# A change to a kernel

A Trainium2 kernel in Tile. Each change is traced through the code before it is run; then its result is given, and at the end why.

## The inputs

From the reference program:

~~~python
kernel_name = 'mk_seq_preln_d1_jaxref_r4_85541d'
_drawn_inputs = setup_inputs
def setup_inputs(seed: int=0):
    np.random.seed(seed)
    _w = jnp.asarray
    def _L0_attn_setup():
        import jax, jax.numpy as jnp
        import numpy as np
        B, T, D, H = (64, 128, 256, 256)
        key = jax.random.key(seed)
        k1, k2, k3 = jax.random.split(key, 3)
        scale = 0.02
        return {'x': jax.random.normal(k1, (B, T, D), dtype=jnp.float32), 'Wi': jax.random.normal(k2, (H, D), dtype=jnp.float32) * scale, 'bi': jnp.zeros((H,), dtype=jnp.float32), 'Wh': jax.random.normal(k3, (H, H), dtype=jnp.float32) * scale, 'bh': jnp.zeros((H,), dtype=jnp.float32)}
    _L0_attn_in = _L0_attn_setup()
    def _L0_ffn_setup():
        import jax, jax.numpy as jnp
        import numpy as np
        B, T, D = (4, 512, 256)
        H, DH, E, SEL = (8, 64, 5, 2)
        def _topk_mask(logits, k):
            _, idx = jax.lax.top_k(logits, k)
            return jnp.sum(jax.nn.one_hot(idx, logits.shape[-1], dtype=logits.dtype), axis=-2)
        key = jax.random.key(seed)
        ks = jax.random.split(key, 7)
        s = 0.02
        x = jax.random.normal(ks[0], (B, T, D), dtype=jnp.float32)
        Wq = jax.random.normal(ks[1], (D, H * DH), dtype=jnp.float32) * s
        Wk = jax.random.normal(ks[2], (D, H * DH), dtype=jnp.float32) * s
        Ws = jax.random.normal(ks[3], (D, H * E), dtype=jnp.float32) * s
        Wd = jax.random.normal(ks[4], (D, H * E), dtype=jnp.float32) * s
        Wv = jax.random.normal(ks[5], (E, D, DH), dtype=jnp.float32) * s
        Wo = jax.random.normal(ks[6], (E, DH, D), dtype=jnp.float32) * s
        return {'x': x, 'Wq': Wq, 'Wk': Wk, 'Ws': Ws, 'Wd': Wd, 'Wv': Wv, 'Wo': Wo}
    _L0_ffn_in = _L0_ffn_setup()
    _d = {'L0_attn_x': _L0_attn_in['x'], 'L0_attn_Wi': _L0_attn_in['Wi'], 'L0_attn_bi': _L0_attn_in['bi'], 'L0_attn_Wh': _L0_attn_in['Wh'], 'L0_attn_bh': _L0_attn_in['bh'], 'L0_ffn_Wq': _L0_ffn_in['Wq'], 'L0_ffn_Wk': _L0_ffn_in['Wk'], 'L0_ffn_Ws': _L0_ffn_in['Ws'], 'L0_ffn_Wd': _L0_ffn_in['Wd'], 'L0_ffn_Wv': _L0_ffn_in['Wv'], 'L0_ffn_Wo': _L0_ffn_in['Wo']}
    _x0 = _d['L0_attn_x']
    _d['L0_attn_x'] = jax.random.normal(jax.random.fold_in(jax.random.key(seed), 1), (2, 2048, 256), dtype=_x0.dtype)
    del _x0
    return _d
def setup_inputs(seed=0):
    import zlib
    import numpy as np
    out = dict(_drawn_inputs(seed))
    spreads = {'L0_attn_bi': (0.0, 0.1), 'L0_attn_bh': (0.0, 0.1)}
    factors = {'L0_ffn_Wq': 8.0,
     'L0_ffn_Wk': 8.0,
     'L0_ffn_Ws': 7.448,
     'L0_ffn_Wd': 5.795,
     'L0_ffn_Wv': 2.752,
     'L0_ffn_Wo': 2.773}
    for name, (base, spread) in spreads.items():
        noise = np.random.default_rng([zlib.crc32(name.encode()), seed]).standard_normal(out[name].shape)
        drawn = base * np.exp(spread * noise) if base else spread * noise
        out[name] = jnp.asarray(drawn.astype(out[name].dtype))
    for name, factor in factors.items():
        out[name] = (out[name] * factor).astype(out[name].dtype)
    return out
~~~

## The kernel

This version passes the check below. Parts that the changes do not touch are left out, as marked.

~~~python
from contextlib import ExitStack
import concourse.bass as bass
import concourse.tile as tile
from concourse import mybir
from concourse.masks import make_identity
from concourse._compat import with_exitstack
F32 = mybir.dt.float32
I32 = mybir.dt.int32
AF = mybir.ActivationFunctionType
ALU = mybir.AluOpType
AX = mybir.AxisListType
P = 128
EPS = 1e-5
PSUM = bass.MemoryType.PSUM
@with_exitstack
def pass_over(
    ctx: ExitStack,
    tc: tile.TileContext,
    x: bass.AP,
    WiT: bass.AP,
    bi: bass.AP,
    WhT: bass.AP,
# ... lines 23 to 27 left out
    Wv: bass.AP,
    Wo: bass.AP,
    out: bass.AP,
    again: bass.AP,
    slow: bool,
):
    nc = tc.nc
    tc_pool, mark = tc.tile_pool, "s" if slow else ""
    def tile_pool(name, **kw):
        return tc_pool(name=name + mark, **kw)
    B, T, D = x.shape
    E, _, DH = Wv.shape
    H = Wq.shape[1] // DH
    KC = D // P
    NCH = T // P
    NP = H // 2
    QB = 512
    NQ = T // QB
    QS = QB // P
    ED = E * DH
    HE = H * E
    SCALE = float(DH) ** -0.5
    const = ctx.enter_context(tile_pool(name="const", bufs=1))
    keep = ctx.enter_context(tile_pool(name="keep", bufs=1))
    early = ctx.enter_context(tile_pool(name="early", bufs=1))
    rw = ctx.enter_context(ExitStack())
    rconst = rw.enter_context(tile_pool(name="rconst", bufs=1))
    xt = []
    for c in range(NCH):
        t = rconst.tile([P, B, D], F32, tag=f"x{c}", name=f"x{c}")
        xt.append(t)
    dram = ctx.enter_context(tile_pool(name="dram", bufs=1, space=bass.MemoryType.DRAM))
    x1d = dram.tile([NCH, P, B, D], F32, name="x1d" + mark)
    yd = dram.tile([B, T // 512, P, 4, E, DH], F32, name="yd" + mark)
    xvd = dram.tile([B, NCH // 4, P, 4, DH, E], F32, name="xvd" + mark)
    def load_x(c):
        nc.sync.dma_start(
            out=xt[c], in_=x.rearrange("b (n s) d -> s n b d", s=NCH)[c]
        )
    load_x(0)
    wi = rconst.tile([P, KC, D], F32, name="wi")
    wh = rconst.tile([P, KC, D], F32, name="wh")
    bias = rconst.tile([P, 2, KC], F32, name="bias")
    bsum = rconst.tile([P, KC], F32, name="bsum")
# ... lines 72 to 76 left out
    ident = const.tile([P, P], F32, name="ident")
    make_identity(nc, ident)
    for c in range(1, NCH):
        load_x(c)
    wsd = const.tile([P, KC, 2 * HE], F32, name="wsd")
    nc.scalar.dma_start(out=wsd[:, :, 0:HE], in_=Ws.rearrange("(c p) g -> p c g", p=P))
    nc.scalar.dma_start(out=wsd[:, :, HE:], in_=Wd.rearrange("(c p) g -> p c g", p=P))
    wq = const.tile([P, KC, H * DH], F32, name="wq")
    wk = const.tile([P, KC, H * DH], F32, name="wk")
    wv = const.tile([P, KC, E, DH], F32, name="wv")
    wo = const.tile([P, (ED + P - 1) // P, D], F32, name="wo")
    nc.sync.dma_start(out=wq, in_=Wq.rearrange("(c p) h -> p c h", p=P))
    nc.sync.dma_start(out=wk, in_=Wk.rearrange("(c p) h -> p c h", p=P))
    for kc in range(KC):
        nc.sync.dma_start(
            out=wv[:, kc], in_=Wv[:, kc * P : (kc + 1) * P, :].rearrange("e p k -> p e k")
        )
    wo_rows = Wo.rearrange("e k d -> (e k) d")
    o_chunks = [(i, min(P, ED - i)) for i in range(0, ED, P)]
    nc.vector.memset(wo[:, len(o_chunks) - 1, :], 0.0)
    for i, (r0, n) in enumerate(o_chunks):
        nc.sync.dma_start(out=wo[0:n, i, :], in_=wo_rows[r0 : r0 + n, :])
    ones32 = const.tile([P, 32], F32, name="ones32")
    nc.vector.memset(ones32, 1.0)
    ramp = const.tile([P, E], F32, name="ramp")
    for e in range(E):
        nc.vector.memset(ramp[:, e : e + 1], float(e))
    xn2T = keep.tile([P, KC, B, T], F32, name="xn2T")
    gates_all = keep.tile([P, NCH, B, 2 * HE], F32, name="gates_all")
    ps_m = ctx.enter_context(tile_pool(name="ps_m", bufs=2, space=PSUM))
    def misc(shape, nm):
        return ps_m.tile(shape, F32, tag="m", name=nm)
    heads = [(b, h) for b in range(B) for h in range(H)]
    HC = NCH // 2
    k_of, q_of = {}, {}
    def keys(i, part):
        b, h = heads[i]
        if part == 0:
            k_of[i] = early.tile([P, HC, P], F32, tag="k", bufs=2, name=f"k{i}")
        pk = misc([P, HC // 2, P], f"pk{i}_{part}")
        c0 = part * HC
        xc = xn2T[:, :, b, :].rearrange("p k (c o n) -> p k c o n", o=2, n=P)
        for kc in range(KC):
            for o in range(2):
                for g in range(0, DH, 32):
                    at_col = o * DH + g
                    nc.tensor.matmul(
                        pk[at_col : at_col + 32],
                        lhsT=wk[:, kc, h * DH + g : h * DH + g + 32],
                        rhs=xc[:, kc, c0 // 2 : (c0 + HC) // 2, o, :],
                        start=kc == 0,
                        stop=kc == KC - 1,
                        tile_position=(0, at_col),
                    )
        nc.scalar.copy(k_of[i][:, c0 // 2 : (c0 + HC) // 2, :], pk)
    def queries(i, part):
        b, h = heads[i]
# ... lines 134 to 147 left out
        q = early.tile([P, QB], F32, tag="q", bufs=2, name=f"q{i}_{part}")
        qs = early.tile([P, QB], F32, tag="qs", bufs=2, name=f"qs{i}_{part}")
# ... lines 150 to 154 left out
    def stats(pool, mv, src, nm):
        st = pool.tile([P, 6], F32, tag="ln_st", name=f"st{nm}")
        nc.vector.bn_stats(st, src)
        nc.vector.bn_aggr(mv, st)
    def guess(pool, mv, n, nm):
        neg = pool.tile([P, n], F32, tag=f"ln_m{n}", name=f"m{nm}")
        nc.vector.tensor_scalar(neg, mv[:, :, 0], -1.0, None, ALU.mult)
        v = pool.tile([P, n], F32, tag=f"ln_v{n}", name=f"v{nm}")
        nc.vector.tensor_scalar(v, mv[:, :, 1], EPS, None, ALU.add)
        half = pool.tile([P, n], I32, tag=f"ln_i{n}", name=f"i{nm}")
        nc.vector.tensor_scalar(half, v.bitcast(I32), 1, None, ALU.logical_shift_right)
        y = pool.tile([P, n], I32, tag=f"ln_y{n}", name=f"y{nm}")
        nc.vector.tensor_scalar(y, half, -1.0, float(0x5F3759DF), ALU.mult, ALU.add)
        return neg, v, y.bitcast(F32)
    def newton(pool, v, y, n, steps, nm):
        for k in steps:
            a = pool.tile([P, n], F32, tag=f"ln_a{n}", name=f"a{nm}_{k}")
            nc.vector.scalar_tensor_tensor(a, y, -0.5, y, ALU.mult, ALU.mult)
            h = pool.tile([P, n], F32, tag=f"ln_h{n}", name=f"h{nm}_{k}")
            nc.vector.tensor_tensor(h, a, v, ALU.mult)
            z = pool.tile([P, n], F32, tag=f"ln_z{n}", name=f"z{nm}_{k}")
            nc.vector.scalar_tensor_tensor(z, h, 1.5, y, ALU.add, ALU.mult)
            y = z
        return y
    def scales(pool, mv, n, nm):
        neg, v, y = guess(pool, mv, n, nm)
        return neg, newton(pool, v, y, n, range(3), nm)
    def normalize(dst, src, neg, y, k, eng=nc.gpsimd):
        eng.tensor_scalar(
            dst, src, neg[:, k : k + 1], y[:, k : k + 1], ALU.add, ALU.mult
        )
    def choose(pool, b, c0, n, half, nm, logits):
# ... lines 187 to 190 left out
        rank = pool.tile([P, n, H, E], F32, tag="rank", bufs=1, name=f"rank{nm}")
# ... lines 192 to 195 left out
        if not half:
            sg = pool.tile([P, n, HE], F32, tag="sg", bufs=2, name=f"sg{nm}")
            nc.scalar.activation(sg, gl, AF.Tanh, scale=0.5)
        later = []
        for d in range(1, E):
            a = pool.tile([P, n, H, E - d], F32, tag=f"later{d}", bufs=1 + (1 < d < 4), name=f"lt{nm}_{d}")
            nc.vector.tensor_tensor(a, g0[:, :, :, d:E], g[:, :, :, 0 : E - d], ALU.is_gt)
            later.append(a)
        def count(d):
            lo, hi = rank[:, :, :, 0 : E - d], rank[:, :, :, d:E]
            nc.gpsimd.tensor_tensor(lo, lo, later[d - 1], ALU.add)
            nc.gpsimd.tensor_tensor(hi, hi, later[d - 1], ALU.subtract)
        def take():
            rank_ = rank.rearrange("p c h e -> p c (h e)")
            if half:
                nc.gpsimd.tensor_scalar(gl, rank_, 1.5, None, ALU.is_lt)
                return
            nc.gpsimd.tensor_scalar(sg, sg, 0.5, 0.5, ALU.mult, ALU.add)
            nc.gpsimd.tensor_scalar(rank_, rank_, 1.5, None, ALU.is_lt)
            nc.gpsimd.tensor_tensor(gl, rank_, sg, ALU.mult)
        return [lambda d=d: count(d) for d in range(1, E)] + [take]
    S = NCH
    NS = P
    NEWTON = 3
    rst = rw.enter_context(tile_pool(name="rst", bufs=1))
    xi = rst.tile([P, KC, S, B, NS], F32, name="xi")
    hs = rst.tile([P, KC, S, B, NS], F32, name="hs")
    ends = rst.tile([P, KC, B, NS + 1], F32, name="ends")
    ones = rst.tile([P, 1], F32, name="ones")
    nc.gpsimd.memset(ends, 0.0)
    nc.gpsimd.memset(ones, 1.0)
    with tile_pool(name="prep", bufs=3) as pp, tile_pool(
        name="lna", bufs=3
    ) as lnp, tile_pool(name="ps_xi", bufs=3, space=PSUM) as ps_xi, tile_pool(
        name="ps_t", bufs=3, space=PSUM
    ) as ps_t, tc.manual_schedule():
        norm_of, turned = {}, {}
        def measure(c0, n):
            mv = pp.tile([P, n * B, 2], F32, tag=f"mv{n}", name=f"mva{c0}")
            for c in range(c0, c0 + n):
                for b in range(B):
                    stats(lnp, mv[:, (c - c0) * B + b, :], xt[c][:, b, :], f"a{c}_{b}")
            neg, y = scales(lnp, mv, n * B, f"a{c0}")
            for c in range(c0, c0 + n):
                norm_of[c] = neg, y, (c - c0) * B
        def turn_in(c):
            neg, y, k = norm_of.pop(c)
            xn = pp.tile([P, B, D], F32, tag="xn", bufs=2, name=f"xn{c}")
            tp = ps_t.tile([P, KC, B, P], F32, tag="tp", name=f"tpa{c}")
            for b in range(B):
                normalize(xn[:, b, :], xt[c][:, b, :], neg, y, k + b)
                for kc in range(KC):
                    nc.tensor.transpose(tp[:, kc, b, :], xn[:, b, kc * P : (kc + 1) * P], ident)
            turned[c] = pp.tile([P, KC, B, P], F32, tag="xnT", bufs=2, name=f"xnT{c}")
            nc.scalar.copy(turned[c], tp)
        def project_in(c):
            xnT = turned.pop(c)
            for mc in range(KC):
                px = ps_xi.tile([P, B, P], F32, tag="px", name=f"px{c}_{mc}")
# ... lines 255 to 281 left out
    TOL = 4 * 2.0**-23
    GC = NCH // 2
    SKIP = 3
    sp = rw.enter_context(tile_pool(name="step", bufs=3))
    lnp = rw.enter_context(tile_pool(name="ln", bufs=2))
    ps_t = ctx.enter_context(ExitStack())
    pst = ps_t.enter_context(tile_pool(name="ps_tb", bufs=2, space=PSUM))
    mv2 = [sp.tile([P, GC, 2], F32, tag=f"mv{g}", bufs=1, name=f"mvb{g}") for g in range(2)]
    hv_of, root_of = {}, {}
    def step(nm, s, prev, h, ps_h):
        for b in range(B):
# ... lines 293 to 296 left out
            pre = sp.tile([P, KC, NS], F32, tag=f"pre{b}", name=f"pre{nm}_{s}_{b}")
            for mc in range(KC):
                ph = ps_h.tile([P, NS], F32, tag=f"ph{b}_{mc}", name=f"ph{nm}_{s}_{b}_{mc}")
# ... lines 300 to 309 left out
    def run(nm, from_zero, keep_states, ps_h, beside=None):
        prev = None if from_zero else (lambda kc, b: ends[:, kc, b, 0:NS])
        for s in range(SKIP if from_zero else 0, S):
# ... lines 313 to 316 left out
            else:
                h = sp.tile([P, KC, B, NS], F32, tag="h", name=f"h{nm}_{s}")
# ... lines 319 to 322 left out
    def turn_back(c, nm):
        tp = pst.tile([P, B, KC, P], F32, tag="tp", name=f"tpb{nm}{c}")
        for b in range(B):
            for kc in range(KC):
                nc.tensor.transpose(tp[:, b, kc, :], hs[:, kc, c, b, :], ident)
        hv_of[c] = sp.tile([P, B, D], F32, tag="hv", bufs=2, name=f"hv{nm}{c}")
        nc.scalar.copy(hv_of[c], tp.rearrange("p b c d -> p b (c d)"))
    def add_back(c, eng):
        eng.tensor_tensor(xt[c], xt[c], hv_of.pop(c), ALU.add)
        nc.sync.dma_start(out=x1d[c], in_=xt[c])
    def stats_back(c, nm):
        stats(lnp, mv2[c // GC][:, c % GC, :], xt[c][:, 0, :], f"b{nm}{c}")
    def roots(mv, n, nm, pool=lnp, split=False):
        ps = misc([P, 4, n], f"rt{nm}")
        m, v, z = ps[:, 0], ps[:, 1], (ps[:, 2], ps[:, 3])
        r = pool.tile([P, 6, n], F32, tag=f"root{n}", bufs=2 if pool is lnp else 1, name=f"root{nm}")
        half, a, i = r[:, 3], r[:, 4], r[:, 5].bitcast(I32)
# ... lines 340 to 365 left out
    def norm_back(c, nm, eng):
        neg, y, off = root_of[c // GC]
        xn = sp.tile([P, 2, D], F32, tag="xn2", bufs=GC // 2, name=f"xn2{nm}_{c}")
        for o in range(2):
            x1, k = xt[c + o][:, 0, :], c % GC + o
            if eng[o] is nc.scalar:
                nc.scalar.activation(
                    xn[:, o, :], x1, AF.Identity, bias=off[:, k : k + 1], scale=y[:, k : k + 1]
                )
            else:
                normalize(xn[:, o, :], x1, neg, y, k, eng[o])
        return xn
    def turn_norm(c, xn, nm):
        tp = pst.tile([P, KC, 2, P], F32, tag="tp", name=f"tpc{nm}{c}")
        for o in range(2):
            for kc in range(KC):
                nc.tensor.transpose(tp[:, kc, o, :], xn[:, o, kc * P : (kc + 1) * P], ident)
        nc.scalar.copy(
            xn2T[:, :, 0, c * P : (c + 2) * P], tp.rearrange("p k o n -> p k (o n)")
        )
# ... lines 386 to 406 left out
    def logits(c0):
        pg = pst.tile([P, B * D], F32, tag="tp", name=f"pgd{c0}")[:, : 4 * 2 * HE]
# ... lines 409 to 419 left out
    def compare():
        N = KC * B * NS
        off = sp.tile([P, KC, B, NS], F32, tag="off", bufs=1, name="off")
        nc.vector.tensor_tensor(off, hs[:, :, S - 1], ends[:, :, :, 1:], ALU.subtract)
        good = sp.tile([P, KC, B, NS], F32, tag="good", bufs=1, name="good")
        nc.vector.tensor_scalar(good, off, TOL, None, ALU.is_le)
        nc.vector.scalar_tensor_tensor(good, off, -TOL, good, ALU.is_ge, ALU.mult)
        count = sp.tile([P, 1], F32, tag="count", bufs=1, name="count")
        nc.vector.tensor_reduce(count, good.rearrange("p c b n -> p (c b n)"), AX.X, ALU.add)
        pc = misc([1, 1], "pc")
        nc.tensor.matmul(pc, lhsT=count, rhs=ones, start=True, stop=True)
        nc.vector.tensor_scalar(again, pc, float(P * N) - 0.5, None, ALU.is_lt)
    with tile_pool(name="ps_h", bufs=1, space=PSUM) as ps_h:
# ... lines 433 to 452 left out
    with tc.manual_schedule():
# ... lines 454 to 460 left out
        keys(0, 0)
        if not slow:
            compare()
        logits(4)
        for c in range(GC, S, 2):
            turn_norm(c, xn_of.pop(c), "d")
    ps_t.close()
    rw.close()
    U_T = NCH // 4
    LAG = U_T + 2
    RING = (LAG + 4, LAG + 3)
    big = ctx.enter_context(tile_pool(name="big", bufs=1))
    ap = ctx.enter_context(tile_pool(name="attn", bufs=2))
    four = ctx.enter_context(tile_pool(name="four", bufs=1))
    ps_o = ctx.enter_context(tile_pool(name="ps_o", bufs=1, space=PSUM))
    scores_only = ctx.enter_context(ExitStack())
    ps_s = scores_only.enter_context(tile_pool(name="ps_s", bufs=2, space=PSUM))
    units = [(i, n) for i in range(len(heads)) for n in range(NQ)]
    NT = len(units) * U_T
    v_of, xq_of, y_of = {}, {}, {}
    ring, m_of, mm_of, mx_of, top_of, o_of, den_of = {}, {}, {}, {}, {}, {}, {}
    def by_quarters(dst, b, c, w):
        for kc in range(KC):
            for g in range(0, P, 32):
                nc.tensor.matmul(
                    dst[g : g + 32],
                    lhsT=xn2T[:, kc, b, c * P + g : c * P + g + 32],
                    rhs=w[:, kc],
                    start=kc == 0,
                    stop=kc == KC - 1,
                    tile_position=(0, g),
                )
    def experts(b, c):
        pv = misc([P, E, DH], f"pv{b}_{c}")
        by_quarters(pv.rearrange("p e k -> p (e k)"), b, c, wv.rearrange("p c e k -> p c (e k)"))
        xw = ap.tile([P, DH, E], F32, tag="xw", bufs=2, name=f"xw{b}_{c}")
        nc.scalar.copy(xw, pv.rearrange("p e k -> p k e"))
        nc.sync.dma_start(out=xvd[b, c // 4, :, c % 4], in_=xw)
    def first_experts(c):
        part = c // 4
        if c % 4 == 0:
            tag = ("y", "y", "xq", "pro")[part]
            xq_of[0, part] = four.tile([P, 4, DH, E], F32, tag=tag, bufs=1 + (tag == "y"), name=f"xf{part}")
        xq = xq_of[0, part]
        pv = ps_o.tile([P, E, DH], F32, tag="d", name=f"pvf{c}") if c % 2 else misc([P, E, DH], f"pvf{c}")
        by_quarters(pv.rearrange("p e k -> p (e k)"), 0, c, wv.rearrange("p c e k -> p c (e k)"))
        nc.scalar.copy(xq[:, c % 4], pv.rearrange("p e k -> p k e"))
        if c % 4 == 3:
            nc.sync.dma_start(out=xvd[0, part], in_=xq)
    def fetch(i, part):
        xq = four.tile([P, 4, DH, E], F32, tag="xq", bufs=1, name=f"xq{i}_{part}")
        nc.sync.dma_start(out=xq, in_=xvd[heads[i][0], part])
        xq_of[i, part] = xq
    def mix(i, part):
        b, h = heads[i]
        if part == 0:
            v_of[i] = ap.tile([P, NCH, DH], F32, tag="v", name=f"v{i}")
        w = gates_all[:, 4 * part : 4 * part + 4, b, h * E : (h + 1) * E]
        wp = misc([P, 4, E], f"wp{i}_{part}")
        nc.vector.tensor_copy(wp, w)
        xq = xq_of[i, part]
        nc.vector.tensor_tensor(
            xq, xq, wp.unsqueeze(2).to_broadcast([P, 4, DH, E]), ALU.mult
        )
    def mix_sum(i, part):
        xq = xq_of.pop((i, part))
        nc.vector.tensor_reduce(v_of[i][:, 4 * part : 4 * part + 4, :], xq, AX.X, ALU.add)
    def scores(t):
        i, n = units[t // HC]
        c = t % HC
        ss = ps_s.tile([P, 2, QB], F32, tag="s", name=f"s{t}")
# ... lines 532 to 543 left out
    def stage(t, ss):
        p = ap.tile([P, 2, QB], F32, tag=f"p{t % 2}", bufs=RING[t % 2], name=f"p{t}")
        nc.scalar.copy(p, ss)
        ring[t] = p
    def largest(t, ss):
        u, c = t // HC, t % HC
        if c == 1:
            m_of[u] = ap.tile([P, 2, QB], F32, tag="mx", bufs=1, name=f"m{u}")
# ... lines 552 to 555 left out
        half = misc([P, QB], f"mh{u}")
        nc.vector.tensor_tensor(half, ss[:, 0, :], m[:, 0, :], ALU.max)
        nc.vector.tensor_tensor(m[:, 1, :], ss[:, 1, :], m[:, 1, :], ALU.max)
        mm_of[u] = ap.tile([P, QB], F32, tag="mm", bufs=1, name=f"mm{u}")
        nc.vector.tensor_tensor(mm_of[u], half, m[:, 1, :], ALU.max)
        m_of.pop(u)
    spare = {}
    def other(nm):
        return spare["pool"].tile([P, QB], F32, tag="z", name=nm)
    def turn_max(u):
        pm = misc([P, QS, P], f"pm{u}")
        mm = mm_of.pop(u)
        for s in range(QS):
            nc.tensor.transpose(pm[:, s, :], mm[:, s * P : (s + 1) * P], ident)
        mx_of[u] = (pm, ap.tile([P, QS], F32, tag="mq", name=f"mq{u}"))
    def reduce_max(u):
        pm, mq = mx_of[u]
        nc.vector.tensor_reduce(mq, pm, AX.X, ALU.max)
    def spread_max(u):
        _, mq = mx_of[u]
        if spare:
            pt = other(f"pt{u}_").rearrange("p (s q) -> p s q", q=P)
        else:
            pt = misc([P, QS, P], f"pt{u}")
        for s in range(QS):
            nc.tensor.transpose(pt[:, s, :], mq[:, s : s + 1].to_broadcast([P, P]), ident)
        pt = pt.rearrange("p s q -> p (s q)")
        if u in top_of:
            top_of[u] = (pt, top_of[u][1])
            return
        top_of[u] = (pt, ap.tile([P, QB], F32, tag="top", name=f"top{u}"))
        nc.scalar.copy(top_of[u][1], pt)
    def subtract(t, on_vector=False):
        u, c = t // HC, t % HC
        p = ring[t]
        on_vector |= c < 2
        eng, top = (nc.vector, top_of[u][0]) if on_vector else (nc.gpsimd, top_of[u][1])
        eng.tensor_tensor(p, p, top.unsqueeze(1).to_broadcast([P, 2, QB]), ALU.subtract)
    def exponential(t):
        nc.scalar.activation(ring[t], ring[t], AF.Exp)
    def products(t):
        u, c = t // HC, t % HC
        i, _ = units[u]
        if c == 0:
            o_of[u] = ps_o.tile([P, QB], F32, tag="o", name=f"o{u}")
        for o in range(2):
            for g in range(0, DH, 32):
                at_col = o * DH + g
                nc.tensor.matmul(
                    o_of[u][at_col : at_col + 32, :],
                    lhsT=v_of[i][:, 2 * c + o, g : g + 32],
                    rhs=ring[t][:, o, :],
                    start=c == 0,
                    stop=c == HC - 1,
                    tile_position=(0, at_col),
                )
    def fold(t):
        nc.gpsimd.dma_start(out=ring[t], in_=ring.pop(t + 1), accum_op=ALU.add)
    def sums(t, t1, first, last):
        u = t // HC
        if first:
            den_of[u] = ps_o.tile([P, QB], F32, tag="d", name=f"d{u}")
        for g in range(4):
            nc.tensor.matmul(
                den_of[u][32 * g : 32 * (g + 1), :],
                lhsT=ones32,
                rhs=ring[(t, t1)[g // 2]][:, g % 2, :],
                start=first,
                stop=last,
                tile_position=(0, 32 * g),
            )
        ring.pop(t)
        ring.pop(t1)
    def take(u):
        o = o_of.pop(u)
        os = ap.tile([P, QB], F32, tag="os", bufs=1, name=f"os{u}")
        nc.scalar.copy(os[0:DH, :], o[0:DH, :])
        nc.vector.tensor_tensor(os[0:DH, :], o[DH:P, :], os[0:DH, :], ALU.add)
        o_of["s", u] = os
    def take_sums(u):
        d, os = den_of.pop(u), o_of["s", u]
        nc.scalar.copy(os[DH:P, :], d[DH:P, :])
        nc.vector.tensor_tensor(os[DH:P, :], d[0:DH, :], os[DH:P, :], ALU.add)
    def weigh(u):
        i, n = units[u]
        b, h = heads[i]
        os = o_of.pop(("s", u))
        po = misc([P, QS, P], f"po{u}")
        for s in range(QS):
            nc.tensor.transpose(po[:, s, :], os[:, s * P : (s + 1) * P], ident)
        den = ap.tile([P, QS], F32, tag="den", name=f"den{u}")
        nc.vector.tensor_reduce(
            den, po.rearrange("p s (g r) -> p s g r", r=32)[:, :, 2:4, 0], AX.X, ALU.add
        )
        rec = po[:, :, DH + 1 : DH + 2]
        nc.vector.reciprocal(rec, den.unsqueeze(2))
        mask = gates_all[:, n * QS : (n + 1) * QS, b, HE + h * E : HE + (h + 1) * E]
        mr = ap.tile([P, QS, E], F32, tag="mr", name=f"mr{u}")
        nc.vector.tensor_tensor(mr, rec.to_broadcast([P, QS, E]), mask, ALU.mult)
        return po, mr
    def masked(dst, po, mr, s, n):
        nc.vector.tensor_tensor(
            dst,
            po[:, s : s + n, 0:DH].unsqueeze(2).to_broadcast([P, n, E, DH]),
            mr[:, s : s + n].unsqueeze(3).to_broadcast([P, n, E, DH]),
            ALU.mult,
        )
    def close(u):
        i, n = units[u]
        b, h = heads[i]
        po, mr = weigh(u)
        pr = four.tile([P, QS, E, DH], F32, tag="pro", bufs=1, name=f"pro{u}")
        masked(pr, po, mr, 0, QS)
        o_of["p", u] = pr
    def fetch_y(u):
        i, n = units[u]
        b, _ = heads[i]
        y_of[b, n] = four.tile([P, QS, E, DH], F32, tag="y", bufs=2, name=f"y{b}_{n}")
        nc.sync.dma_start(out=y_of[b, n], in_=yd[b, n])
    def close_last(u, outs):
        i, n = units[u]
        b, _ = heads[i]
        po, mr = weigh(u)
        y = y_of[b, n]
        pr = four.tile([P, QS, E, DH], F32, tag="pro", bufs=1, name=f"pro{u}")
        def ready(s):
            masked(pr[:, s : s + 1], po, mr, s, 1)
            nc.vector.tensor_tensor(y[:, s], y[:, s], pr[:, s], ALU.add)
        ready(0)
        project_out(*outs[0])
        ready(1)
        project_out(*outs[1], True)
        for s in range(QS):
            turn_out(*outs[2 + s])
            if s + 2 < QS:
                ready(s + 2)
            if s:
                project_out(*outs[1 + s], s % 2 == 0)
        project_out(*outs[-1], True)
    def gather(u):
        i, n = units[u]
        b, h = heads[i]
        pr = o_of.pop(("p", u))
        if h == 0:
            nc.sync.dma_start(out=yd[b, n], in_=pr)
        elif h < H - 1:
            nc.gpsimd.dma_start(out=yd[b, n], in_=pr, accum_op=ALU.add)
        else:
            y = y_of[b, n]
            nc.gpsimd.tensor_tensor(y, y, pr, ALU.add)
    yT_of = {"n": 0}
    yT_all = [big.tile([P, len(o_chunks), P], F32, name=f"yT{k}") for k in range(2)]
    for yT in yT_all:
        nc.gpsimd.memset(yT[:, len(o_chunks) - 1, :], 0.0)
    def turn_out(b, c):
        yf = y_of[b, c // QS][:, c % QS].rearrange("p e k -> p (e k)")
        py = other(f"py{b}_{c}")[:, : len(o_chunks) * P] if spare else misc([P, len(o_chunks) * P], f"py{b}_{c}")
        py = py.rearrange("p (k n) -> p k n", n=P)
        for k, (r0, m) in enumerate(o_chunks):
            nc.tensor.transpose(py[0:m, k, :], yf[:, r0 : r0 + m], ident)
        yT = yT_all[yT_of["n"] % 2]
        yT_of["n"] += 1
        full = sum(m == P for _, m in o_chunks)
        nc.scalar.copy(yT[:, 0:full, :], py[:, 0:full, :])
        for k, (r0, m) in enumerate(o_chunks):
            if m < P:
                nc.scalar.copy(yT[0:m, k, :], py[0:m, k, :])
        z = yT_of.pop(("z", b, c), None)
        if z is None:
            z = ap.tile([P, D], F32, tag="z", bufs=3, name=f"z{b}_{c}")
            nc.sync.dma_start(out=z, in_=x1d[c, :, b, :])
        yT_of[b, c] = (yT, z)
    def load_z(b, n):
        z = ap.tile([P, QS, D], F32, tag="p1", bufs=RING[1], name=f"zz{b}_{n}")
        nc.sync.dma_start(out=z, in_=x1d[n * QS : (n + 1) * QS, :, b, :].rearrange("c p d -> p c d"))
        for s in range(QS):
            yT_of["z", b, n * QS + s] = z[:, s, :]
    def project_out(b, c, at_end=False):
        yT, z = yT_of.pop((b, c))
        pz = other(f"pz{b}_{c}")[:, :D] if at_end else misc([P, D], f"pz{b}_{c}")
        for k, (r0, m) in enumerate(o_chunks):
            for g in range(0, P, 32):
                nc.tensor.matmul(
                    pz[g : g + 32],
                    lhsT=yT[:, k, g : g + 32],
                    rhs=wo[:, k, :],
                    start=k == 0,
                    stop=k == len(o_chunks) - 1,
                    tile_position=(0, g),
                )
        nc.vector.tensor_tensor(z, pz, z, ALU.add)
        nc.sync.dma_start(out=out[b].rearrange("(n s) d -> s n d", s=NCH)[c], in_=z)
    late = {}
    def load_late(b, c):
        late["x", c] = ap.tile([P, D], F32, tag="xl", name=f"xl{b}_{c}_{len(late)}")
        nc.sync.dma_start(out=late["x", c], in_=x1d[c, :, b, :])
    def stats_late(b, c):
        if c == 0:
            late["mv"] = ap.tile([P, NCH, 2], F32, tag="mvl", bufs=1, name=f"mvl{b}")
        stats(ap, late["mv"][:, c, :], late["x", c], f"l{b}_{c}")
    def scales_late(b, part):
        if part == 0:
            late["r"] = roots(late["mv"], NCH, f"l{b}", ap, True)
            next(late["r"])
            next(late["r"])
        else:
            *_, late["s"] = late["r"]
    def normalize_late(b, c):
        normalize(late["x", c], late["x", c], *late["s"][:2], c)
    def turn_late(b, c):
        tp = misc([P, KC, P], f"tpl{b}_{c}")
        for kc in range(KC):
            nc.tensor.transpose(tp[:, kc, :], late["x", c][:, kc * P : (kc + 1) * P], ident)
        nc.scalar.copy(xn2T[:, :, b, c * P : (c + 1) * P], tp)
    def logits_late(b, c):
        pg = misc([P, 2 * HE], f"pgl{b}_{c}")
        by_quarters(pg, b, c, wsd)
        nc.scalar.copy(gates_all[:, c, b, :], pg)
    def logits_first(c0):
        pg = misc([P, 4, 2 * HE], f"pgf{c0}")
        for c in range(c0, c0 + 4):
            for kc in range(KC):
                nc.tensor.matmul(
                    pg[:, c - c0, :],
                    lhsT=xn2T[:, kc, 0, c * P : (c + 1) * P],
                    rhs=wsd[:, kc, :],
                    start=kc == 0,
                    stop=kc == KC - 1,
                )
        nc.scalar.copy(gates_all[:, c0 : c0 + 4, 0, :], pg)
    def gates(b, part, half, at_once):
        logits = misc([P, HC, HE], f"lg{b}_{part}_{half}")
        todo = choose(ap, b, part * HC, HC, half, f"{b}_{part}_{half}", logits)
        for f in todo if at_once else ():
            f()
        late["c"] = [] if at_once else todo
    def gates_go_on():
        late["c"].pop(0)()
    before, between, first_behind, behind = {}, {}, {}, {}
    def at(table, T, f, *a):
        table.setdefault(T, []).append(lambda: f(*a))
    H_T = NQ * U_T
# ... lines 798 to 804 left out
    for i, (b, h) in enumerate(heads):
# ... lines 806 to 815 left out
        for part in range(4):
            if i == 0:
                at(behind, (3, 5, 6, 7)[part], mix, i, part)
                at(behind, (3, 5, 6, 7)[part], mix_sum, i, part)
            else:
                T = T0 + U_T * (part - 2) + 2
                at(behind, T - 2, fetch, i, part)
                at(behind, T, mix, i, part)
                at(before, T + 1, mix_sum, i, part)
        if h == H - 3 and b + 1 < B:
            for c in range(NCH):
                T = T0 + c // 2 * U_T + 1
                at(before if c % 2 else behind, T + c % 2, experts, b + 1, c)
    for b in range(1, B):
        T0 = (b - 1) * H * H_T + 2 * LAG + 3
        for c in range(NCH):
            T = T0 + c // 2 * U_T
            at(behind, T - 2 + c % 2, load_late, b, c)
            at(between, T + c % 2, stats_late, b, c)
        T0 += NCH // 2 * U_T
        for part in range(2):
            at(behind, T0 + 3, scales_late, b, part)
            T0 += U_T
        for c in range(NCH):
            T = T0 + c // 2 * U_T + c % 2
            at(behind, T - 2, load_late, b, c)
            at(behind, T, normalize_late, b, c)
            at(behind, T + 2, turn_late, b, c)
            at(behind if c % 2 else before, T + 3, logits_late, b, c)
        T0 += 2 * NCH + U_T
        for part in range(2):
            for half in range(2):
                at(behind, T0, gates, b, part, half, False)
                for k in range(E):
                    at(behind, T0 + 1 + k, gates_go_on)
                T0 += 2 * U_T
        assert T0 <= b * H * H_T
    for u, (i, n) in enumerate(units):
        b, h = heads[i]
        T1 = (u + 1) * U_T
        if T1 < NT:
            at(first_behind, T1, spread_max, u)
        outs = [(b, n * QS + s) for s in range(QS)]
        if T1 + LAG < NT and h == H - 1:
            at(behind, T1 + LAG, fetch_y, u)
        if T1 + LAG + 1 < NT - 1:
            at(behind, T1 + LAG + 1, take_sums, u)
            at(behind, T1 + LAG + 2, close, u)
            at(behind, T1 + LAG + 3 + (h < H - 1), gather, u)
        if h == H - 1 and n < NQ - 3:
            T = T1 + LAG + 4
            for o, t, p in zip(outs, (0, 1, 3, 3), (1, 2, 3, 4)):
                if T + t < NT:
                    at(before if o[1] % QS == 2 else behind, T + t, turn_out, *o)
                if T + p < NT:
                    at(behind if o[1] % QS == 2 else before, T + p, project_out, *o)
        if h == H - 1 and b < B - 1 and n >= NQ - 3:
            T = T1 + LAG + 4
            for o, t, p in zip(outs, (0, 1, 3, 3), (1, 2, 3, 4)):
                at(before if o[1] % QS == 2 else behind, T + t, turn_out, *o)
                at(behind if o[1] % QS == 2 else before, T + p, project_out, *o)
    def drain():
        w, v, u = len(units) - 3, len(units) - 2, len(units) - 1
        tv, tu = HC * v, HC * u
        outs = [(B - 1, c) for c in range(NCH)]
        turned, projected = 2, 1
        def turn(n=1):
            nonlocal turned
            for _ in range(n):
                turn_out(*outs[turned])
                turned += 1
        def project(n=1):
            nonlocal projected
            for _ in range(n):
                project_out(*outs[projected])
                projected += 1
        load_z(B - 1, NQ - 3)
        load_z(B - 1, NQ - 2)
        spread_max(v)
        turn_max(u)
        subtract(tv + 6, True)
        subtract(tv + 7)
        reduce_max(u)
        take_sums(w)
        exponential(tv + 5)
        project()
# ... lines 902 to 907 left out
        exponential(tv + 7)
        subtract(tu, True)
        close(w)
        gather(w)
        turn()
        exponential(tu)
        subtract(tu + 1, True)
        exponential(tu + 1)
        subtract(tu + 7)
        subtract(tu + 2, True)
        products(tv + 6)
        products(tv + 7)
        fold(tv + 6)
        turn()
        fetch_y(v)
        project()
        load_z(B - 1, NQ - 1)
        take(v)
        sums(tv, tv + 2, True, False)
        exponential(tu + 2)
        subtract(tu + 3, True)
        exponential(tu + 3)
        subtract(tu + 4, True)
        project()
        products(tu)
        products(tu + 1)
        turn()
        fold(tu)
        subtract(tu + 5, True)
        exponential(tu + 4)
        turn()
        project()
        products(tu + 2)
        products(tu + 3)
        fold(tu + 2)
        sums(tv + 4, tv + 6, False, True)
        take_sums(v)
        exponential(tu + 5)
        subtract(tu + 6, True)
        turn()
        project()
        exponential(tu + 6)
# ... lines 950 to 952 left out
        turn()
        fetch_y(u)
        project()
# ... lines 956 to 960 left out
        project()
        sums(tu, tu + 2, True, False)
        sums(tu + 4, tu + 5, False, False)
        sums(tu + 6, tu + 7, False, True)
        take_sums(u)
        turn()
        turn()
        project()
        turn()
        project()
        turn()
        close_last(u, outs[-QS - 2 :])
    with tc.manual_schedule():
        for T in range(NT):
            new = (2 * T, 2 * T + 1)
            sub = [t for t in (2 * (T - LAG + 1), 2 * (T - LAG + 1) + 1) if 0 <= t < 2 * NT]
            old = [t for t in (2 * (T - LAG), 2 * (T - LAG) + 1) if 0 <= t < 2 * NT]
            u_old = (T - LAG) // U_T - 1
            done = (T - LAG) % U_T == 0 and 0 <= u_old < len(units)
            fresh = sub and sub[0] % HC == 0
            if done:
                take(u_old)
# ... lines 983 to 986 left out
            if T % U_T == 0:
                stage(new[1], ss[1])
                if T > 0:
                    turn_max(T // U_T - 1)
                    reduce_max(T // U_T - 1)
                for f in between.pop(T, []):
                    f()
                largest(new[1], ss[1])
            else:
                for f in between.pop(T, []):
                    f()
                largest(new[1], ss[1])
# ... lines 999 to 1003 left out
            if fresh:
                subtract(sub[1])
            k = T - LAG
            first = T % U_T == 0
            if first and k > 0:
# ... lines 1009 to 1028 left out
        spare["pool"] = ctx.enter_context(tile_pool(name="ps_z", bufs=4, space=PSUM))
        drain()
@with_exitstack
def rnn_then_switchhead_kernel(ctx: ExitStack, tc: tile.TileContext, *args):
    nc = tc.nc
    flags = ctx.enter_context(tc.tile_pool(name="flags", bufs=1))
    again = flags.tile([1, 1], I32, name="again")
    pass_over(tc, *args, again, False)
    flag = nc.values_load(again[0:1, 0:1], min_val=0, max_val=1)
    with tc.If(flag > 0):
        pass_over(tc, *args, again, True)
# ... lines 1040 to 1051 left out
):
# ... lines 1053 to 1070 left out
    for name, a in ins.items():
        a = np.ascontiguousarray(a)
        arrays[f"in_{name}"] = a
        args.append(
            nc.dram_tensor(f"in_{name}", a.shape, mybir.dt.from_np(a.dtype), kind="ExternalInput").ap()
        )
    o = nc.dram_tensor("out_0", tuple(L0_attn_x.shape), F32, kind="ExternalOutput").ap()
# ... lines 1078 to 1082 left out
~~~

## The check

Each version is built for the chip and then run in the instruction-level simulator with its race detector on. The run must end, and the outputs must be finite and agree with the reference within bounds. A version can fail by a data race, a semaphore race, a deadlock, NaN or inf, wrong values, a read of memory that it has not written, or a refusal by the build. The simulator fills memory that was never written with NaN and refuses most reads of bytes that still belong to an earlier tile. Tile gives a tile its slot at its first write; tiles of one tag take their slots in the order in which the code first writes them, while other ready work may be reordered; a deadlock over slots is found when the kernel is built.

## Change 1, to the kernel above

~~~diff
--- before.py
+++ after.py
@@ -58,7 +58,7 @@
         xt.append(t)
     dram = ctx.enter_context(tile_pool(name="dram", bufs=1, space=bass.MemoryType.DRAM))
     x1d = dram.tile([NCH, P, B, D], F32, name="x1d" + mark)
-    yd = dram.tile([B, T // 512, P, 4, E, DH], F32, name="yd" + mark)
+    yd = dram.tile([B, T // 512, P, E, 4, DH], F32, name="yd" + mark)
     xvd = dram.tile([B, NCH // 4, P, 4, DH, E], F32, name="xvd" + mark)
     def load_x(c):
         nc.sync.dma_start(
@@ -84,18 +84,15 @@
     wq = const.tile([P, KC, H * DH], F32, name="wq")
     wk = const.tile([P, KC, H * DH], F32, name="wk")
     wv = const.tile([P, KC, E, DH], F32, name="wv")
-    wo = const.tile([P, (ED + P - 1) // P, D], F32, name="wo")
+    wo = const.tile([P, E, D], F32, name="wo")
     nc.sync.dma_start(out=wq, in_=Wq.rearrange("(c p) h -> p c h", p=P))
     nc.sync.dma_start(out=wk, in_=Wk.rearrange("(c p) h -> p c h", p=P))
     for kc in range(KC):
         nc.sync.dma_start(
             out=wv[:, kc], in_=Wv[:, kc * P : (kc + 1) * P, :].rearrange("e p k -> p e k")
         )
-    wo_rows = Wo.rearrange("e k d -> (e k) d")
-    o_chunks = [(i, min(P, ED - i)) for i in range(0, ED, P)]
-    nc.vector.memset(wo[:, len(o_chunks) - 1, :], 0.0)
-    for i, (r0, n) in enumerate(o_chunks):
-        nc.sync.dma_start(out=wo[0:n, i, :], in_=wo_rows[r0 : r0 + n, :])
+    for p0 in range(0, P, DH):
+        nc.sync.dma_start(out=wo[p0 : p0 + DH], in_=Wo.rearrange("e k d -> k e d"))
     ones32 = const.tile([P, 32], F32, name="ones32")
     nc.vector.memset(ones32, 1.0)
     ramp = const.tile([P, E], F32, name="ramp")
@@ -493,7 +490,7 @@
     def experts(b, c):
         pv = misc([P, E, DH], f"pv{b}_{c}")
         by_quarters(pv.rearrange("p e k -> p (e k)"), b, c, wv.rearrange("p c e k -> p c (e k)"))
-        xw = ap.tile([P, DH, E], F32, tag="xw", bufs=2, name=f"xw{b}_{c}")
+        xw = ap.tile([P, DH, E], F32, tag="w", bufs=4, name=f"xw{b}_{c}")
         nc.scalar.copy(xw, pv.rearrange("p e k -> p k e"))
         nc.sync.dma_start(out=xvd[b, c // 4, :, c % 4], in_=xw)
     def first_experts(c):
@@ -656,42 +653,38 @@
     def masked(dst, po, mr, s, n):
         nc.vector.tensor_tensor(
             dst,
-            po[:, s : s + n, 0:DH].unsqueeze(2).to_broadcast([P, n, E, DH]),
-            mr[:, s : s + n].unsqueeze(3).to_broadcast([P, n, E, DH]),
+            po[:, s : s + n, 0:DH].unsqueeze(1).to_broadcast([P, E, n, DH]),
+            mr[:, s : s + n].rearrange("p s e -> p e s").unsqueeze(3).to_broadcast([P, E, n, DH]),
             ALU.mult,
         )
     def close(u):
         i, n = units[u]
         b, h = heads[i]
         po, mr = weigh(u)
-        pr = four.tile([P, QS, E, DH], F32, tag="pro", bufs=1, name=f"pro{u}")
+        pr = four.tile([P, E, QS, DH], F32, tag="pro", bufs=1, name=f"pro{u}")
         masked(pr, po, mr, 0, QS)
         o_of["p", u] = pr
     def fetch_y(u):
         i, n = units[u]
         b, _ = heads[i]
-        y_of[b, n] = four.tile([P, QS, E, DH], F32, tag="y", bufs=2, name=f"y{b}_{n}")
+        y_of[b, n] = four.tile([P, E, QS, DH], F32, tag="y", bufs=2, name=f"y{b}_{n}")
         nc.sync.dma_start(out=y_of[b, n], in_=yd[b, n])
     def close_last(u, outs):
         i, n = units[u]
         b, _ = heads[i]
         po, mr = weigh(u)
         y = y_of[b, n]
-        pr = four.tile([P, QS, E, DH], F32, tag="pro", bufs=1, name=f"pro{u}")
+        pr = four.tile([P, E, QS, DH], F32, tag="pro", bufs=1, name=f"pro{u}")
         def ready(s):
-            masked(pr[:, s : s + 1], po, mr, s, 1)
-            nc.vector.tensor_tensor(y[:, s], y[:, s], pr[:, s], ALU.add)
+            masked(pr[:, :, s : s + 2], po, mr, s, 2)
+            nc.vector.tensor_tensor(y[:, :, s : s + 2], y[:, :, s : s + 2], pr[:, :, s : s + 2], ALU.add)
         ready(0)
         project_out(*outs[0])
-        ready(1)
+        turn_out(*outs[1])
+        ready(2)
         project_out(*outs[1], True)
-        for s in range(QS):
-            turn_out(*outs[2 + s])
-            if s + 2 < QS:
-                ready(s + 2)
-            if s:
-                project_out(*outs[1 + s], s % 2 == 0)
-        project_out(*outs[-1], True)
+        turn_out(*outs[2])
+        project_out(*outs[2], True)
     def gather(u):
         i, n = units[u]
         b, h = heads[i]
@@ -704,50 +697,62 @@
             y = y_of[b, n]
             nc.gpsimd.tensor_tensor(y, y, pr, ALU.add)
     yT_of = {"n": 0}
-    yT_all = [big.tile([P, len(o_chunks), P], F32, name=f"yT{k}") for k in range(2)]
-    for yT in yT_all:
-        nc.gpsimd.memset(yT[:, len(o_chunks) - 1, :], 0.0)
+    yT_one = big.tile([P, E, P], F32, name="yT")
     def turn_out(b, c):
-        yf = y_of[b, c // QS][:, c % QS].rearrange("p e k -> p (e k)")
-        py = other(f"py{b}_{c}")[:, : len(o_chunks) * P] if spare else misc([P, len(o_chunks) * P], f"py{b}_{c}")
-        py = py.rearrange("p (k n) -> p k n", n=P)
-        for k, (r0, m) in enumerate(o_chunks):
-            nc.tensor.transpose(py[0:m, k, :], yf[:, r0 : r0 + m], ident)
-        yT = yT_all[yT_of["n"] % 2]
+        y = y_of[b, c // QS]
         yT_of["n"] += 1
-        full = sum(m == P for _, m in o_chunks)
-        nc.scalar.copy(yT[:, 0:full, :], py[:, 0:full, :])
-        for k, (r0, m) in enumerate(o_chunks):
-            if m < P:
-                nc.scalar.copy(yT[0:m, k, :], py[0:m, k, :])
-        z = yT_of.pop(("z", b, c), None)
-        if z is None:
-            z = ap.tile([P, D], F32, tag="z", bufs=3, name=f"z{b}_{c}")
-            nc.sync.dma_start(out=z, in_=x1d[c, :, b, :])
-        yT_of[b, c] = (yT, z)
+        yT = yT_one
+        if spare:
+            yT = ap.tile([P, 2, QB], F32, tag="p0", bufs=RING[0], name=f"yT{b}_{c}")
+            yT = yT.rearrange("p o q -> p (o q)")[:, : E * P].rearrange("p (e n) -> p e n", n=P)
+        for e0, e1 in ((0, E // 2 + 1), (E // 2 + 1, E)):
+            nm = f"py{b}_{c}_{e0}"
+            py = (other(nm) if spare else misc([P, QB], nm))[:, : (e1 - e0) * P]
+            py = py.rearrange("p (e n) -> p e n", n=P)
+            for e in range(e0, e1):
+                nc.tensor.transpose(
+                    py[:, e - e0, :],
+                    y[:, e, c % QS : c % QS + 2, :].rearrange("p s k -> p (s k)"),
+                    ident,
+                )
+            nc.scalar.copy(yT[:, e0:e1, :], py)
+        for o in range(2):
+            if ("z", b, c + o) not in yT_of:
+                load_z1(b, c + o)
+        yT_of[b, c] = yT
+    def load_z1(b, c):
+        yT_of["z", b, c] = ap.tile([P, D], F32, tag="w", bufs=4, name=f"z{b}_{c}")
+        nc.sync.dma_start(out=yT_of["z", b, c], in_=x1d[c, :, b, :])
     def load_z(b, n):
         z = ap.tile([P, QS, D], F32, tag="p1", bufs=RING[1], name=f"zz{b}_{n}")
         nc.sync.dma_start(out=z, in_=x1d[n * QS : (n + 1) * QS, :, b, :].rearrange("c p d -> p c d"))
         for s in range(QS):
             yT_of["z", b, n * QS + s] = z[:, s, :]
     def project_out(b, c, at_end=False):
-        yT, z = yT_of.pop((b, c))
-        pz = other(f"pz{b}_{c}")[:, :D] if at_end else misc([P, D], f"pz{b}_{c}")
-        for k, (r0, m) in enumerate(o_chunks):
-            for g in range(0, P, 32):
-                nc.tensor.matmul(
-                    pz[g : g + 32],
-                    lhsT=yT[:, k, g : g + 32],
-                    rhs=wo[:, k, :],
-                    start=k == 0,
-                    stop=k == len(o_chunks) - 1,
-                    tile_position=(0, g),
-                )
-        nc.vector.tensor_tensor(z, pz, z, ALU.add)
-        nc.sync.dma_start(out=out[b].rearrange("(n s) d -> s n d", s=NCH)[c], in_=z)
+        yT = yT_of.pop((b, c))
+        pzs = []
+        for o in range(2):
+            nm = f"pz{b}_{c + o}"
+            pzs.append(other(nm)[:, :D] if at_end else misc([P, D], nm))
+        for e in range(E):
+            for o, pz in enumerate(pzs):
+                half = slice(o * DH, (o + 1) * DH)
+                for g in range(0, P, 32):
+                    nc.tensor.matmul(
+                        pz[g : g + 32],
+                        lhsT=yT[half, e, g : g + 32],
+                        rhs=wo[half, e, :],
+                        start=e == 0,
+                        stop=e == E - 1,
+                        tile_position=(o * DH, g),
+                    )
+        for o, pz in enumerate(pzs):
+            z = yT_of.pop(("z", b, c + o))
+            nc.vector.tensor_tensor(z, pz, z, ALU.add)
+            nc.sync.dma_start(out=out[b].rearrange("(n s) d -> s n d", s=NCH)[c + o], in_=z)
     late = {}
     def load_late(b, c):
-        late["x", c] = ap.tile([P, D], F32, tag="xl", name=f"xl{b}_{c}_{len(late)}")
+        late["x", c] = ap.tile([P, D], F32, tag="w", bufs=4, name=f"xl{b}_{c}_{len(late)}")
         nc.sync.dma_start(out=late["x", c], in_=x1d[c, :, b, :])
     def stats_late(b, c):
         if c == 0:
@@ -850,47 +855,40 @@
                     at(behind, T0 + 1 + k, gates_go_on)
                 T0 += 2 * U_T
         assert T0 <= b * H * H_T
+    PLACES = [(0, (behind, 0), (before, 1)), (2, (behind, 1), (behind, 3))]
     for u, (i, n) in enumerate(units):
         b, h = heads[i]
         T1 = (u + 1) * U_T
         if T1 < NT:
             at(first_behind, T1, spread_max, u)
-        outs = [(b, n * QS + s) for s in range(QS)]
         if T1 + LAG < NT and h == H - 1:
             at(behind, T1 + LAG, fetch_y, u)
         if T1 + LAG + 1 < NT - 1:
             at(behind, T1 + LAG + 1, take_sums, u)
             at(behind, T1 + LAG + 2, close, u)
             at(behind, T1 + LAG + 3 + (h < H - 1), gather, u)
-        if h == H - 1 and n < NQ - 3:
+        if h == H - 1 and (n < NQ - 3 or b < B - 1):
             T = T1 + LAG + 4
-            for o, t, p in zip(outs, (0, 1, 3, 3), (1, 2, 3, 4)):
-                if T + t < NT:
-                    at(before if o[1] % QS == 2 else behind, T + t, turn_out, *o)
-                if T + p < NT:
-                    at(behind if o[1] % QS == 2 else before, T + p, project_out, *o)
-        if h == H - 1 and b < B - 1 and n >= NQ - 3:
-            T = T1 + LAG + 4
-            for o, t, p in zip(outs, (0, 1, 3, 3), (1, 2, 3, 4)):
-                at(before if o[1] % QS == 2 else behind, T + t, turn_out, *o)
-                at(behind if o[1] % QS == 2 else before, T + p, project_out, *o)
+            for o, (tab, t), (tab1, t1) in PLACES:
+                if T + max(t, t1) < NT:
+                    at(tab, T + t, turn_out, b, n * QS + o)
+                    at(tab1, T + t1, project_out, b, n * QS + o)
     def drain():
         w, v, u = len(units) - 3, len(units) - 2, len(units) - 1
         tv, tu = HC * v, HC * u
-        outs = [(B - 1, c) for c in range(NCH)]
-        turned, projected = 2, 1
-        def turn(n=1):
+        outs = [(B - 1, c) for c in range(0, NCH, 2)]
+        turned, projected = 1, 1
+        def turn():
             nonlocal turned
-            for _ in range(n):
-                turn_out(*outs[turned])
-                turned += 1
-        def project(n=1):
+            turn_out(*outs[turned])
+            turned += 1
+        def project():
             nonlocal projected
-            for _ in range(n):
-                project_out(*outs[projected])
-                projected += 1
+            project_out(*outs[projected])
+            projected += 1
+        for c in range(2, QS):
+            load_z1(B - 1, c)
         load_z(B - 1, NQ - 3)
-        load_z(B - 1, NQ - 2)
         spread_max(v)
         turn_max(u)
         subtract(tv + 6, True)
@@ -898,7 +896,7 @@
         reduce_max(u)
         take_sums(w)
         exponential(tv + 5)
-        project()
+        turn()
         spread_max(u)
         products(tv + 4)
         products(tv + 5)
@@ -909,7 +907,7 @@
         subtract(tu, True)
         close(w)
         gather(w)
-        turn()
+        project()
         exponential(tu)
         subtract(tu + 1, True)
         exponential(tu + 1)
@@ -918,24 +916,20 @@
         products(tv + 6)
         products(tv + 7)
         fold(tv + 6)
-        turn()
         fetch_y(v)
-        project()
-        load_z(B - 1, NQ - 1)
+        load_z(B - 1, NQ - 2)
         take(v)
         sums(tv, tv + 2, True, False)
         exponential(tu + 2)
         subtract(tu + 3, True)
         exponential(tu + 3)
         subtract(tu + 4, True)
-        project()
+        turn()
         products(tu)
         products(tu + 1)
-        turn()
         fold(tu)
         subtract(tu + 5, True)
         exponential(tu + 4)
-        turn()
         project()
         products(tu + 2)
         products(tu + 3)
@@ -945,20 +939,18 @@
         exponential(tu + 5)
         subtract(tu + 6, True)
         turn()
-        project()
         exponential(tu + 6)
         products(tu + 4)
         products(tu + 5)
         exponential(tu + 7)
-        turn()
         fetch_y(u)
+        load_z(B - 1, NQ - 1)
         project()
         close(v)
         gather(v)
         products(tu + 6)
         products(tu + 7)
         take(u)
-        project()
         sums(tu, tu + 2, True, False)
         sums(tu + 4, tu + 5, False, False)
         sums(tu + 6, tu + 7, False, True)
@@ -966,10 +958,7 @@
         turn()
         turn()
         project()
-        turn()
-        project()
-        turn()
-        close_last(u, outs[-QS - 2 :])
+        close_last(u, outs[-3:])
     with tc.manual_schedule():
         for T in range(NT):
             new = (2 * T, 2 * T + 1)
~~~

### Trace

1. The hunks, in order.
 - `yd` becomes `[B, NQ, P, E, 4, DH]`.
 - `wo` becomes `[P, E, D]`, with Wo's rows loaded twice, at partitions 0 and 64. `o_chunks` and the memset go.
 - `xw`, `z` and `xl` merge into tag "w", bufs=4.
 - `masked`, `close`, `fetch_y` and `close_last` turn E-major, and `ready` takes two columns.
 - `yT_all` becomes `yT_one`, or tag "p0" while `spare` is set. `turn_out` handles a pair of chunks with two PSUM tiles in turn.
 - `project_out` handles a pair with two `pz` tiles open together, each with one row tile's worth of `yT`.
 - The `PLACES` table replaces the old places, and `drain` counts pairs.

2. Numbers: B=2, T=2048, D=256, H=8, E=5, DH=64, NCH=16, NQ=4, QS=4, HC=8, U_T=4, LAG=6, 64 units, NT=256. PSUM in the last phase: `ps_m` 2 banks, `ps_o` 2 (tags o and d), `ps_z` 4, which makes 8.

3. Layout. Does every user of `y` and `yd` agree? `close` writes `[P, E, QS, DH]`, `gather` stores or accumulates it into `yd[b, n]` of the same shape, and `fetch_y` reads it back. `masked` takes `po` as `[P,1,n,DH]` and `mr` as `[P,E,n,1]`, both broadcast to `[P,E,n,DH]`. One input is in PSUM, the other in SBUF, which the Trainium skill's PSUM page allows for VectorE. The shapes agree.

4. `turn_out`: `y[:, e, c % QS : c % QS + 2, :]` is 128 contiguous columns, so the transpose puts chunk c on partitions 0–63 and c+1 on 64–127. The groups e 0–2 and 3–4 take 384 and 256 columns, inside one bank. All of `yT` is written by the two copies, so the dropped memset is not needed. `wo` is written on all 128 partitions by the loop over `p0` = 0, 64.

5. `project_out` operands: `lhsT=yT[half, e, g : g + 32]` has K=64 starting at partition 0 or 64, matched by `wo[half, e, :]` and `tile_position=(o * DH, g)`. Could two row tiles meet in one PSUM bank? Each `pz` is its own tile, padded to a bank, so they lie in different banks. The arithmetic sums five experts of 64 rows, as the reference needs.

6. Space in the last phase: "w" is 4×1280 = 5120 against 2560+3072+2048 = 7680; `yT` is 2560 against 3072; `wo` grows by 2048. The net is 1024 bytes less.

7. Space in the recurrence phase, where `wo` adds 2048. In bytes: const 17184, keep 43008, early 16384, rconst 36928, rst 67648, flags 32, step 28832, ln 448. The sum is 210464 of about 212992. The left-out lines may hold further tiles, so this leaves a small doubt, with about 2,400 bytes visible as free.

8. Counts in `drain`. In the loop, unit 60 (b=1, n=0) has T = 244+10 = 254: pair 0 passes `T + 1 < NT`, pair 2 does not (257). So `turned, projected = 1, 1` is right. The printed calls turn indices 1 to 5 and project 1 to 4; `close_last(u, outs[-3:])` projects 5, turns and projects 6, then 7. Each of the 8 pairs is done once.

9. `y` slots (bufs=2): `fetch_y(v)` comes after index 1's turn, the last reader of y(1,0); `fetch_y(u)` comes after index 3's turn, the last of y(1,1). `gather(w)` precedes index 2's turn, and `gather(v)` precedes index 4's. These orders hold. For `z`, the `load_z` calls for chunks 4–7, 8–11 and 12–15 all precede their turns, and `load_z1` supplies 2 and 3.

10. "p0" slots: at the drain, even tiles 496 to 510 are live, 8 of 10. Index 1's `yT` has a free slot; later ones follow `sums(tv, tv + 2, ...)` and its successors, which free more.

11. Now the "m" tag, bufs=2, with `project_out` holding two. Which other "m" tiles can be open across it? In the loop, `roots` runs at T=50 and T=54, but the first `project_out` is at T = 116+10+1 = 127. `spread_max` holds `pt` from T≡0 to the `fresh` subtracts at T≡1 (mod 4); `project_out` falls at T≡3 and at T≡1 in `behind`. The printed `if fresh: subtract(sub[1])` points to the subtracts coming first, though the dispatch of `behind` is left out. In `drain`, `spread_max` uses `other`.

12. `close_last` is different. `po, mr = weigh(u)` takes an "m" slot: `po = misc([P, QS, P], ...)`. `ready(0)` reads it. Then `project_out(*outs[0])` runs with `at_end` False, so both `pz` are `misc([P, D], nm)`. Only after that come `turn_out(*outs[1])` and `ready(2)`, whose `masked(pr[:, :, s : s + 2], po, mr, s, 2)` reads `po` last. Three "m" tiles are needed: `po`, pz(10), pz(11). There are two slots.

13. Can one slot open earlier? pz(10) takes the slot beside `po`. For e=0 TensorE writes four quarters of pz(10) for o=0, then the first quarter of pz(11) for o=1, which needs a slot.
 - pz(10) is released by `nc.vector.tensor_tensor(z, pz, z, ALU.add)`, which needs pz(10)'s matmuls for e=1..4. Those stand behind pz(11)'s first matmul on TensorE.
 - `po` is released by `ready(2)` on VectorE, which stands behind the two adds of `project_out`.
 So TensorE waits for VectorE and VectorE for TensorE.

14. Could the order be relaxed so that `ready(2)` goes first? `drain()` is called inside `with tc.manual_schedule():`, so the written order per engine is the order issued. The former code opened one `pz` beside `po`, exactly two; the pairing adds the third. No condition guards this path: `close_last` runs once in every pass.

15. `project_out(*outs[1], True)` and the last one use `other`, with four slots, and come after `ready(2)`; they add no second cycle.

16. Weighing: the layout, counts, `y` and "p0" slots close. The recurrence-phase space is a small doubt resting on unseen lines. The cycle in `close_last` follows from printed lines and is certain under the written order. The expected result is a deadlock over the "m" slots, found when the kernel is built.

Verdict before the run: it deadlocks (chance of passing: 6 in 100).

### Result

The version deadlocked.

~~~text
DeadlockException: Deadlock detected!
Tile pz1_11_17064 (needed by I-17069, InstMatmult from kernel.py::741) is waiting for a slot of tag 'm' of pool 'ps_m' (bufs=2); all of that tag's slots are held by po63_17050, pz1_10_17063.
If the tiles on a line above must be live at the same time, raise bufs= for their tag or give some of them another tag.
  line 1067, in kernel: with tile.TileContext(nc) as tc:
~~~

## Trying a fix

Steps 11 to 13 found this fault: `po63` and `pz1_10` hold both slots of tag 'm' in `ps_m`, and `pz1_11`, needed by the matmul I-17069, finds none. The first `project_out` of `close_last` must take its pair from `other`, as the later two do.

~~~diff
--- before.py
+++ after.py
@@ -680,5 +680,5 @@
             nc.vector.tensor_tensor(y[:, :, s : s + 2], y[:, :, s : s + 2], pr[:, :, s : s + 2], ALU.add)
         ready(0)
-        project_out(*outs[0])
+        project_out(*outs[0], True)
         turn_out(*outs[1])
         ready(2)
~~~

Only `po` then holds an "m" slot until `ready(2)`. Both `pz` tiles of chunks 10 and 11 come from the four slots of tag "z" in `ps_z`; earlier `py` tiles there are released by scalar copies already issued, and two slots remain for the next `py` pair. No PSUM or SBUF is added. What is left is a second fault that the build stopped short of: a bank collision or race among the row tiles, wrong values, or space resting on unseen lines. Chance of passing: 85 in 100.

The patched version passed the check.

The run confirms that "m" was short by one slot in `close_last`, and no second fault showed; the patched version was not run on a chip. The patch cures the fault and keeps the pairing. It takes two of the four "z" slots while `pz` is open. The "must" before the patch is too strong: by the printed code, moving `ready(2)` above the first `project_out` would release `po` first and is another place to mend; it was not run.

## Why change 1 failed

A tile takes its slot at its first write and keeps it until its last access; a manual schedule keeps the written order on each engine. The check's statement gives the slot at the first write; that the manual schedule keeps the written order is inferred, and the message's list of holders agrees with it.

Before the change, `project_out` opened one `pz` beside `po`, so the two "m" slots were exactly enough, although `po` was read again by later `ready` calls.

On a chip. The build stops while the instructions are being ordered, so no program exists and nothing reaches a chip.

The trace in hindsight. Steps 12 and 13 decided it, and they hold.

Step 7's sum recounts to 210464 bytes, with about 2,400 of about 212,800 visible as free. That step and step 11 rested partly on left-out lines. The patched version has the same `wo` and the same loop placement, so its pass settles both doubts for the check, along with the `y`, "p0" and `PLACES` checks of steps 8 to 10.

To carry over. When a helper is changed to hold more tiles of a shared tag at once, count them at each call site together with the tiles of that tag that are already open and accessed again afterwards, against `bufs`. Under a manual schedule, count in the written order.
